# AdaLN transformer block with linear attention and top-2 low-rank experts

A Trainium2 kernel in raw Bass, and a series of changes to it. Each change is traced through the code, then its result is given.

The kernel walks `NT` token tiles of 128 rows, first building modulation vectors, keys, values, queries and per-batch key-value sums, then applying attention and a top-2 mixture of experts tile by tile. SP moves data, Pool computes inverse square roots, key sums and gated output weights, ACT applies exponentials and rounds operands to a high part, DVE normalises and forms most of the low parts, and PE multiplies and transposes. SBUF buffers sit at fixed offsets and many share bytes with an earlier use, while PSUM work goes to eight named banks. Each engine has its own instruction stream with `Fori` loops, and ordering between engines comes from counting semaphores, most with an expected value computed from the tile number.

## The inputs

The reference program's inputs, by name, type and shape:

~~~text
L0_attn_x: float32 [2, 1024, 512]
L0_attn_cos: float32 [1024, 32]
L0_attn_sin: float32 [1024, 32]
L0_attn_Wq: float32 [512, 512]
L0_attn_Wk: float32 [512, 512]
L0_attn_Wv: float32 [512, 512]
L0_attn_Wo: float32 [512, 512]
L0_ffn_router_w: float32 [512, 8]
L0_ffn_Wa: float32 [8, 512, 128]
L0_ffn_Wb: float32 [8, 128, 512]
L0_c: float32 [2, 512]
L0_wmod: float32 [512, 3072]
~~~

## The kernel

This version passes the check below. Parts that the changes do not touch are left out, as marked.

~~~python
from contextlib import ExitStack
import concourse.bass as bass
from concourse import mybir
ALU = mybir.AluOpType
ACT = mybir.ActivationFunctionType
AX = mybir.AxisListType
F32 = mybir.dt.float32
F32R = mybir.dt.float32r
U32 = mybir.dt.uint32
P = 128
LN_EPS = 1e-5
DEN_EPS = 1e-6
NORM_FLOOR = 1e-12
GATE_FLOOR = 0.25
KB = 1024
CA, SA, SB, CB, GA, GB = range(6)
IN_WMOD = [1, 0, 3, 4, 2, 5]
Q, K, V = range(3)
def adaln_block(nc, x, c_cols, wq, wk, wv, wo, router, wa, wb, wmod, out):
    TOK, C = x.shape
    B = c_cols.shape[2]
    E, R, _ = wb.shape
    KC = C // P
    NT = TOK // P
    TB = NT // B
    DH = 32
    H = C // DH
    NB = E * R // C
    EPB = E // NB
# ... lines 30 to 32 left out
    def chunked(w):
        return w.rearrange("(k p) n -> p k n", p=P)
    BASE = 16512
    ROW = C * 4
    WQKV_AT = BASE
    WO_AT = WQKV_AT + 2 * 3 * KC * ROW
    XQ_AT = WO_AT + KC * ROW
    U_AT = XQ_AT + NT * ROW
    WA_AT = U_AT + 2 * B * KC * ROW
    MODS_AT = WA_AT + 2 * KC * NB * ROW
    STAGE_AT = MODS_AT + 6 * B * ROW
    SMALL_AT = STAGE_AT + 13 * ROW
    def at(name, shape, dt, offset):
        return nc.alloc_sbuf_tensor_at(name, shape, dt, offset=offset)
    w_hi = at("w_hi", [P, 3, KC, C], F32R, WQKV_AT)
# ... lines 48 to 62 left out
    mods = at("mods", [P, 6, B, C], F32, MODS_AT)
    def stage(name, n, dt=F32, rows=1, shape=None):
        return at(name, shape or [P, rows * C], dt, STAGE_AT + n * ROW)
    h = stage("h", 0)
    hT_hi = stage("hT_hi", 1, F32R)
    hT_lo = stage("hT_lo", 2, F32R)
    exp_k, relu_k = stage("exp_k", 3), stage("relu_k", 4)
    exp_q, relu_q = stage("exp_q", 5), stage("relu_q", 6)
    k_sb, v_sb = stage("k_sb", 7), stage("v_sb", 8)
    k_acc = stage("k_acc", 9)
    kv_sb = stage("kv_sb", 10)
    mod_acc = [stage("mod_acc0", 11), stage("mod_acc1", 12)]
    gate_sign = at("gate_sign", [P, C], F32, STAGE_AT + 10 * ROW)
    qzT_hi, qzT_lo = stage("qzT_hi", 3, F32R), stage("qzT_lo", 4, F32R)
    s_sb = stage("s_sb", 7, rows=NB)
    q_ksum = at("q_ksum", [P, C], F32, MODS_AT + (SA * B + 0) * ROW)
    qz = at("qz", [P, C], F32, MODS_AT + (SA * B + 1) * ROW)
    square = at("square", [P, C], F32, MODS_AT + (GA * B + 0) * ROW)
    ffn = at("ffn", [P, C], F32, MODS_AT + (GA * B + 1) * ROW)
    small_end = [SMALL_AT]
    def small(name, shape, dt=F32):
        n = 1
        for d in shape[1:]:
            n *= d
        t = at(name, shape, dt, small_end[0])
        small_end[0] += -(-n * 4 // 32) * 32
        return t
# ... lines 90 to 123 left out
    with ExitStack() as ctx:
        banks = [ctx.enter_context(nc.psum_tensor(f"bank{n}", [P, C], F32)) for n in range(8)]
# ... lines 126 to 131 left out
        def sem(name):
            return ctx.enter_context(nc.semaphore(name))
# ... lines 134 to 166 left out
        def wait(eng, s, value):
            if not (isinstance(value, int) and value <= 0):
                eng.wait_ge(s, value)
        def wait_apart(eng, passed, s, value):
            wait(eng, s, value)
            if not isinstance(value, int):
                eng.sem_inc(passed, 1)
        def cols(j, width=P):
            return slice(j * width, (j + 1) * width)
        def f32(t):
            return t.bitcast(F32)
        LOGITS = 2 * P
        CONSTANTS = 6 + P // DH + E
# ... lines 180 to 182 left out
        def _(sp):
            def load_wmod(n):
                j = IN_WMOD[n]
                return sp.dma_start(wmod_raw[:, n, :, :], chunked(wmod[:, cols(j, C)]))
            def load_wo(b):
                return sp.dma_start(wo_f[:], chunked(wo)).then_inc(wo_in, 16)
# ... lines 189 to 203 left out
            def reload_x(n):
                sp.wait_ge(qz_ready, n + 1)
                sp.dma_start(xq[:, n, :], x_t[:, n, :]).then_inc(x_again, 16)
                wait_apart(sp, sp_passed, x_again, 16 * (n + 1))
            def store(n):
                sp.wait_ge(out_ready, n + 1)
                sp.dma_start(out_t[:, n, :], xq[:, n, :]).then_inc(out_done, 16)
# ... lines 211 to 213 left out
            LAG = 4
# ... lines 215 to 223 left out
        def _(pool):
# ... lines 225 to 228 left out
            pool.wait_ge(ident_ready, 1)
            pool.wait_ge(const_ready, CONSTANTS)
            def inverse_std(m):
                pool.wait_ge(stats_ready, m + 1)
                wait_apart(pool, pool_passed, h_ready, m)
                nc.gpsimd.tensor_scalar(var_eps[:], mean_var[:, 1:2], LN_EPS, None, ALU.add).then_inc(var_ready, 1)
                pool.wait_ge(var_ready, m + 1)
                nc.gpsimd.tensor_tensor(rstd[:], var_eps[:], minus_half[:], ALU.pow).then_inc(rstd_ready, 1)
            inverse_std(0)
            def add_k(i, first):
                pool.wait_ge(k_ready, i + 1)
                if first:
                    wait(pool, ksum_mm, i // TB)
                    nc.gpsimd.tensor_copy(k_acc[:], k_sb[:]).then_inc(k_added, 1)
                else:
                    pool.wait_ge(k_added, i)
                    nc.gpsimd.tensor_tensor(k_acc[:], k_acc[:], k_sb[:], ALU.add).then_inc(k_added, 1)
            def split_wa(t):
                here = cols(t, C) if isinstance(t, int) else bass.ts(t, C)
                hi, lo, src = (w[:].rearrange("p k n -> p (k n)")[:, here] for w in (wa_hi, wa_lo, wa_raw))
                nc.gpsimd.tensor_copy(hi, src).then_inc(wa_hi_ready, 1)
                wait_apart(pool, pool_passed, wa_hi_ready, t + 1)
                nc.gpsimd.tensor_tensor(lo, src, f32(hi), ALU.subtract).then_inc(wa_ready, 1)
            def gate_wo(b):
                pool.wait_ge(wo_in, 16 * (b + 1))
                pool.wait_ge(gates_ready, 2)
                nc.gpsimd.tensor_tensor(wo_f[:], wo_f[:], mods[:, GA, b, :].unsqueeze(1).broadcast_to((P, KC, C)),
                                        ALU.mult).then_inc(wo_gated, 1)
            for b in range(B):
                i = b * TB
                inverse_std(i + 1)
                add_k(i, True)
                if b == 1:
                    pool.wait_ge(wa_in, 16)
                    pool.wait_ge(mod_acc_ready, 6 * B)
                    split_wa(0)
                with pool.Fori(1, TB - 2) as t:
                    inverse_std(b * TB + t + 1)
                    add_k(b * TB + t, False)
                    if b == 1:
                        split_wa(t)
                for t in (TB - 2, TB - 1):
                    i = b * TB + t
                    if i + 1 < NT:
                        inverse_std(i + 1)
                    if t == TB - 2:
                        gate_wo(b)
                    add_k(i, False)
                    if b == 1:
                        split_wa(t)
            def inverse_norm(n):
                pool.wait_ge(sq_ready, n + 1)
                wait_apart(pool, pool_passed, logits_ready, n)
                nc.gpsimd.tensor_scalar(sq_floor[:], sq_sum[:], NORM_FLOOR * NORM_FLOOR, None, ALU.max).then_inc(sq_floored, 1)
                pool.wait_ge(sq_floored, n + 1)
                nc.gpsimd.tensor_tensor(inv_norm[:], sq_floor[:], minus_half[:], ALU.pow).then_inc(norm_ready, 1)
            def add_ffn(n):
                pool.wait_ge(ffn_ready, n + 1)
                nc.gpsimd.tensor_tensor(xq[:, n, :], xq[:, n, :], ffn[:], ALU.add).then_inc(out_ready, 1)
            def step(i, has_prev, has_next):
                if has_next:
                    inverse_std(NT + i + 1)
                    inverse_norm(i + 1)
                if has_prev:
                    add_ffn(i - 1)
# ... lines 294 to 302 left out
        def _(act):
            act.wait_ge(c_in, 16)
            nc.scalar.activation(exp_c[:], c_sb[:], ACT.Exp, scale=-1.0).then_inc(c_exp, 1)
            def split_w(j):
                act.wait_ge(w_in[j], 16)
                nc.scalar.activation(w_hi[:, j, :, :], raw[:, j, :, :], ACT.Copy).then_inc(w_hi_ready, 1)
            def spread_mod(u, bank, n, b):
                wait_apart(act, act_passed, mod_mm, u + 1)
                nc.scalar.activation(mods[:, n, b, :], mod_ps[bank][:], ACT.Identity,
                                     bias=mod_bias[:, bass.ds(n, 1)]).then_inc(mod_ready, 1)
            def split_hT(m, last_read=None):
                act.wait_ge(h_transposed, m + 1)
                if last_read is not None:
                    act.wait_ge(*last_read)
                nc.scalar.activation(hT_hi[:], hT_ps[:], ACT.Copy).then_inc(hT_hi_ready, 1)
# ... lines 318 to 324 left out
            def phi_parts_k(i):
                act.wait_ge(k_mm, i + 1)
                wait(act, k_ready, i)
                nc.scalar.activation(exp_k[:], k_ps[:], ACT.Exp)
                nc.scalar.activation(relu_k[:], k_ps[:], ACT.Relu).then_inc(k_parts, 1)
            def copy_v(i):
                act.wait_ge(v_mm, i + 1)
                wait(act, kv_mm, i)
                nc.scalar.activation(v_sb[:], v_ps[:], ACT.Copy).then_inc(v_ready, 1)
            def phi_parts_q(i):
                act.wait_ge(q_mm, i + 1)
                wait(act, q_ready, i)
                nc.scalar.activation(exp_q[:], q_ps[:], ACT.Exp)
                nc.scalar.activation(relu_q[:], q_ps[:], ACT.Relu).then_inc(q_parts, 1)
            def tile(i, u=None, n=None):
                phi_parts_k(i)
                if u is not None:
                    for e in range(B):
                        spread_mod(u + e, e, *(n[e] if isinstance(n, list) else (n, e)))
                copy_v(i)
                split_hT(i + 1, (q_mm, i + 1))
                phi_parts_q(i)
            def sum_k_out(b):
                act.wait_ge(ksum_mm, b + 1)
                act.wait_ge(h_ready, (b + 1) * TB)
                nc.scalar.activation(mods[:, CA, b, :], ksum_ps[:], ACT.Copy).then_inc(ksum_ready, 1)
            def split_m(b):
                for j in range(KC):
                    act.wait_ge(m_mm, b * KC + j + 1)
                    nc.scalar.activation(m_hi[:, b, j, :], m_ps[b][j][:], ACT.Copy).then_inc(m_hi_ready, 1)
            tile(0)
            tile(1, 2, [(CA, 1), (SA, 1)])
# ... lines 357 to 362 left out
            with act.Fori(TB, NT - 1) as i:
                tile(i)
            def split_qz(n):
                act.wait_ge(qz_transposed, n + 1)
                wait(act, attn_mm, n)
                nc.scalar.activation(qzT_hi[:], t_ps[:], ACT.Copy).then_inc(qzT_hi_ready, 1)
            def square_sum(n):
                act.wait_ge(h_ready, NT + n + 1)
                wait(act, norm_ready, n)
                nc.scalar.activation(square[:], h[:], ACT.Square, accum_out=sq_sum[:]).then_inc(sq_ready, 1)
            def weights(i):
                act.wait_ge(logit_T_mm, i + 1)
                nc.scalar.activation(logits_T[:], logit_ps[0:2 * E, 0:P], ACT.Copy).then_inc(logits_T_ready, 1)
                act.wait_ge(top2_step, TOP2 * i + 4)
                nc.scalar.activation(ratio[:], gap[:], ACT.Exp).then_inc(ratio_ready, 1)
            def split_sT(i):
                act.wait_ge(s_transposed, i + 1)
                for j in range(NB):
                    last = nc.scalar.activation(sT_hi[:, j * EPB:(j + 1) * EPB, :], sT_ps[j][:], ACT.Copy)
                last.then_inc(sT_hi_ready, 1)
            def first_step():
                weights(0)
                square_sum(1)
                split_qz(2)
                split_sT(0)
                split_hT(NT + 1)
            def step(i, has_next, has_second):
                weights(i)
                if has_second:
                    split_qz(i + 2)
                if has_next:
                    square_sum(i + 1)
                    split_hT(NT + i + 1)
                split_sT(i)
            phi_parts_k(NT - 1)
            copy_v(NT - 1)
            act.wait_ge(k_ready, NT)
            split_qz(0)
            phi_parts_q(NT - 1)
            sum_k_out(1)
            split_qz(1)
            split_m(1)
            square_sum(0)
            split_hT(NT)
            first_step()
            act.wait_ge(wb_in, 16)
            for g in range(2):
                e = slice(g * E // 2, (g + 1) * E // 2)
                nc.scalar.activation(wb_hi[:, e, :], wb_raw[:, e, :], ACT.Copy).then_inc(wb_hi_ready, 1)
            with act.Fori(1, NT - 3) as i:
                step(i, True, True)
            for i in range(NT - 3, NT):
                step(i, i + 1 < NT, i + 2 < NT)
        @block.vector
        def _(dve):
            nc.vector.memset(head_mask[:], 0.0).then_inc(const_ready, 1)
            dve.wait_ge(const_ready, 1)
            for j in range(P // DH):
                nc.vector.memset(head_mask[cols(j, DH), cols(j, DH)], 1.0).then_inc(const_ready, 1)
            nc.vector.memset(ones[:], 1.0).then_inc(const_ready, 1)
            nc.vector.memset(minus_half[:], -0.5).then_inc(const_ready, 1)
# ... lines 424 to 430 left out
            dve.wait_ge(c_exp, 1)
            nc.vector.tensor_scalar(exp_c[:], exp_c[:], 1.0, None, ALU.add).then_inc(silu_step, 1)
            dve.wait_ge(silu_step, 1)
            nc.vector.reciprocal(exp_c[:], exp_c[:]).then_inc(silu_step, 1)
            dve.wait_ge(silu_step, 2)
            nc.vector.tensor_tensor(silu_c[:], exp_c[:], c_sb[:], ALU.mult).then_inc(silu_ready, 1)
            dve.wait_ge(silu_ready, 1)
            def mod_sum(u, bank, n, b):
                acc = mod_acc[bank]
                wait(dve, mod_mm, u - 1)
                nc.vector.tensor_scalar(acc[:], wmod_raw[:, n, 0, :], silu_c[:, 0, b:b + 1], None,
                                        ALU.mult).then_inc(mod_step, 1)
                for k in range(1, KC):
                    dve.wait_ge(mod_step, (KC - 1) * u + k)
                    last = nc.vector.scalar_tensor_tensor(out=acc[:], in0=wmod_raw[:, n, k, :], scalar=silu_c[:, k, b:b + 1],
                                                          in1=acc[:], op0=ALU.mult, op1=ALU.add)
                    last.then_inc(mod_step if k < KC - 1 else mod_acc_ready, 1)
            def floor_gate(g, n, b):
                gate = mods[:, n, b, :]
                nc.vector.tensor_scalar(gate_sign[:], gate, 0.0, 2.0, ALU.is_ge, ALU.mult).then_inc(gate_step, 1)
                dve.wait_ge(gate_step, 3 * g + 1)
                nc.vector.tensor_scalar(gate_sign[:], gate_sign[:], -1.0, None, ALU.add).then_inc(gate_step, 1)
                dve.wait_ge(gate_step, 3 * g + 2)
                nc.vector.tensor_tensor(gate, gate, gate_sign[:], ALU.mult).then_inc(gate_step, 1)
                dve.wait_ge(gate_step, 3 * g + 3)
                nc.vector.scalar_tensor_tensor(out=gate, in0=gate, scalar=GATE_FLOOR, in1=gate_sign[:],
                                               op0=ALU.max, op1=ALU.mult).then_inc(gates_ready, 1)
                dve.wait_ge(gates_ready, g + 1)
            def statistics(m, src):
                nc.vector.bn_stats(out=bn6[:], in_=src).then_inc(bn_ready, 1)
                dve.wait_ge(bn_ready, m + 1)
                wait_apart(dve, dve_passed, rstd_ready, m)
                nc.vector.bn_aggr(out=mean_var[:], in_=bn6[:]).then_inc(stats_ready, 1)
                dve.wait_ge(stats_ready, m + 1)
            def modulate(m, src, scale, shift):
                wait(dve, h_transposed, m)
                nc.vector.scalar_tensor_tensor(out=h[:], in0=src, scalar=mean_var[:, 0:1], in1=scale,
                                               op0=ALU.subtract, op1=ALU.mult).then_inc(scaled_ready, 1)
                dve.wait_ge(scaled_ready, m + 1)
                dve.wait_ge(rstd_ready, m + 1)
                nc.vector.scalar_tensor_tensor(out=h[:], in0=h[:], scalar=rstd[:, 0:1], in1=shift,
                                               op0=ALU.mult, op1=ALU.add).then_inc(h_ready, 1)
            def rest_of_hT(m):
                dve.wait_ge(hT_hi_ready, m + 1)
                nc.vector.tensor_tensor(hT_lo[:], hT_ps[:], f32(hT_hi[:]), ALU.subtract).then_inc(hT_lo_ready, 1)
            def rest_of_w(j, n):
                dve.wait_ge(w_hi_ready, n + 1)
                nc.vector.tensor_tensor(w_lo[:, j, :, :], raw[:, j, :, :], f32(w_hi[:, j, :, :]),
                                        ALU.subtract).then_inc(w_lo_ready, 1)
# ... lines 480 to 483 left out
            statistics(0, xq[:, 0, :])
            dve.wait_ge(mod_ready, 2)
            modulate(0, xq[:, 0, :], mods[:, CA, 0, :], mods[:, SA, 0, :])
            rest_of_w(K, 0)
# ... lines 488 to 490 left out
            def next_norm(i, b):
                statistics(i, xq[:, i, :])
                modulate(i, xq[:, i, :], mods[:, CA, b, :], mods[:, SA, b, :])
            def phi_k(i):
                dve.wait_ge(k_parts, i + 1)
                wait(dve, k_added, i)
                wait(dve, kv_mm, i)
                nc.vector.scalar_tensor_tensor(out=k_sb[:], in0=exp_k[:], scalar=1.0, in1=relu_k[:],
                                               op0=ALU.min, op1=ALU.add).then_inc(k_ready, 1)
            def phi_q(i):
                dve.wait_ge(q_parts, i + 1)
                nc.vector.scalar_tensor_tensor(out=xq[:, i, :], in0=exp_q[:], scalar=1.0, in1=relu_q[:],
                                               op0=ALU.min, op1=ALU.add).then_inc(q_ready, 1)
            def tile(i, b, u=None, n=None, gates=None):
                next_norm(i + 1, b)
                units = [] if u is None else [(u + e, e, *(n[e] if isinstance(n, list) else (n, e))) for e in range(B)]
                if units:
                    mod_sum(*units[0])
                if gates is not None:
                    dve.wait_ge(mod_ready, B * (gates + GA + 1))
                    floor_gate(B * gates, gates + GA, 0)
                phi_k(i)
                if units:
                    mod_sum(*units[1])
                if gates is not None:
                    floor_gate(B * gates + 1, gates + GA, 1)
                rest_of_hT(i + 1)
                phi_q(i)
            def mask_kv(b):
                dve.wait_ge(kv_mm, (b + 1) * TB)
                wait(dve, m_mm, b * KC)
                nc.vector.tensor_tensor(kv_sb[:].rearrange("p (j e) -> p j e", e=P),
                                        kv_ps[:].rearrange("p (j e) -> p j e", e=P),
                                        head_mask[:].unsqueeze(1).broadcast_to((P, KC, P)),
                                        ALU.mult).then_inc(kv_ready, 1)
            def rest_of_m(b):
                for j in range(KC):
                    dve.wait_ge(m_hi_ready, b * KC + j + 1)
                    nc.vector.tensor_tensor(m_lo[:, b, j, :], m_ps[b][j][:], f32(m_hi[:, b, j, :]),
                                            ALU.subtract).then_inc(m_ready, 1)
            dve.wait_ge(x_in[1], 16)
            tile(0, 0, 2, [(CA, 1), (SA, 1)])
            dve.wait_ge(wmod_in[2], 16 * 4)
            with dve.Fori(1, 5) as t:
                tile(t, 0, 2 * t + 2, t + 1)
            for g in range(2):
                tile(TB - 3 + g, 0, gates=g)
            dve.wait_ge(router_in, 16)
            nc.vector.tensor_copy(router_2[:, :, 0:E], router_raw[:]).then_inc(router_hi_ready, 1)
            dve.wait_ge(router_hi_ready, 1)
            nc.vector.tensor_tensor(router_2[:, :, E:2 * E], router_raw[:], f32(router_2[:, :, 0:E]),
                                    ALU.subtract).then_inc(router_ready, 1)
            dve.wait_ge(x_in[2], 16)
            tile(TB - 1, 1)
            mask_kv(0)
            rest_of_m(0)
            with dve.Fori(TB, NT - 1) as i:
                tile(i, 1)
            def normalise_q(n):
                ksum = mods[:, CA, n // TB, :]
                wait(dve, q_ksum_ready, n)
                nc.vector.tensor_tensor(q_ksum[:], xq[:, n, :], ksum, ALU.mult).then_inc(q_ksum_ready, 1)
                dve.wait_ge(q_ksum_ready, n + 1)
                nc.vector.tensor_reduce(den[:], q_ksum[:].rearrange("p (h d) -> p h d", d=DH), AX.X,
                                        ALU.add).then_inc(den_step, 1)
                dve.wait_ge(den_step, 3 * n + 1)
                nc.vector.tensor_scalar(den_eps[:], den[:], DEN_EPS, None, ALU.add).then_inc(den_step, 1)
                dve.wait_ge(den_step, 3 * n + 2)
                nc.vector.reciprocal(z[:], den_eps[:]).then_inc(den_step, 1)
                dve.wait_ge(den_step, 3 * n + 3)
                wait(dve, qz_transposed, n)
                nc.vector.tensor_tensor(qz[:].rearrange("p (h d) -> p h d", d=DH),
                                        xq[:, n, :].rearrange("p (h d) -> p h d", d=DH),
                                        z[:].unsqueeze(2).broadcast_to((P, H, DH)), ALU.mult).then_inc(qz_ready, 1)
            def rest_of_qz(n):
                dve.wait_ge(qzT_hi_ready, n + 1)
                nc.vector.tensor_tensor(qzT_lo[:], t_ps[:], f32(qzT_hi[:]), ALU.subtract).then_inc(qzT_lo_ready, 1)
            def add_attention(n):
                dve.wait_ge(attn_mm, n + 1)
                dve.wait_ge(x_again, 16 * (n + 1))
                nc.vector.tensor_tensor(xq[:, n, :], xq[:, n, :], attn_ps[:], ALU.add).then_inc(x1_ready, 1)
                wait_apart(dve, dve_passed, x1_ready, n + 1)
            def norm_2(n, between=None):
                b = n // TB
                statistics(NT + n, xq[:, n, :])
                if between is not None:
                    rest_of_qz(between)
                wait(dve, sq_ready, n)
                modulate(NT + n, xq[:, n, :], mods[:, CB, b, :], mods[:, SB, b, :])
            def top2(n):
                base = TOP2 * n
                dve.wait_ge(logit_mm, n + 1)
                dve.wait_ge(norm_ready, n + 1)
                nc.vector.tensor_scalar(logit_lo[:], logit_ps[:, LOGITS + E:LOGITS + 2 * E], inv_norm[:, 0:1], None,
                                        ALU.mult).then_inc(top2_step, 1)
                dve.wait_ge(top2_step, base + 1)
                nc.vector.scalar_tensor_tensor(out=logits[:], in0=logit_ps[:, LOGITS:LOGITS + E], scalar=inv_norm[:, 0:1],
                                               in1=logit_lo[:], op0=ALU.mult, op1=ALU.add).then_inc(logits_ready, 1)
                wait_apart(dve, dve_passed, logits_ready, n + 1)
                nc.vector.max(out=top[:], in_=logits[:]).then_inc(top2_step, 1)
                wait_apart(dve, dve_passed, top2_step, base + 2)
                nc.vector.max_index(top_at[:], top[:], logits[:]).then_inc(top2_step, 1)
                dve.wait_ge(top2_step, base + 3)
                nc.vector.tensor_tensor(gap[:], top[:, 1:2], top[:, 0:1], ALU.subtract).then_inc(top2_step, 1)
                nc.vector.tensor_copy(top_at_f[:], top_at[:, 0:2]).then_inc(top2_step, 1)
                dve.wait_ge(ratio_ready, n + 1)
                nc.vector.tensor_scalar(ratio_1[:], ratio[:], 1.0, None, ALU.add).then_inc(top2_step, 1)
                dve.wait_ge(top2_step, base + 6)
                nc.vector.reciprocal(weight[:, 0:1], ratio_1[:]).then_inc(top2_step, 1)
                dve.wait_ge(top2_step, base + 7)
                nc.vector.tensor_tensor(weight[:, 1:2], ratio[:], weight[:, 0:1], ALU.mult).then_inc(top2_step, 1)
                dve.wait_ge(top2_step, base + 8)
                nc.vector.tensor_scalar(combine_0[:], expert_no[:], top_at_f[:, 0:1], weight[:, 0:1],
                                        ALU.is_equal, ALU.mult)
                nc.vector.tensor_scalar(combine_1[:], expert_no[:], top_at_f[:, 1:2], weight[:, 1:2],
                                        ALU.is_equal, ALU.mult).then_inc(top2_step, 1)
                dve.wait_ge(top2_step, base + 9)
                nc.vector.tensor_tensor(combine[:], combine_0[:], combine_1[:], ALU.add).then_inc(top2_step, 1)
                dve.wait_ge(top2_step, base + 10)
            def scale_up(n):
                dve.wait_ge(up_mm, n + 1)
                wait(dve, s_transposed, n)
                for j in range(NB):
                    last = nc.vector.tensor_tensor(
                        s_sb[:, cols(j, C)].rearrange("p (e r) -> p e r", r=R),
                        up_ps[j][:].rearrange("p (e r) -> p e r", r=R),
                        combine[:, j * EPB:(j + 1) * EPB].unsqueeze(2).broadcast_to((P, EPB, R)), ALU.mult)
                last.then_inc(s_ready, 1)
            def rest_of_s(n):
                dve.wait_ge(sT_hi_ready, n + 1)
                for j in range(NB):
                    last = nc.vector.tensor_tensor(sT_lo[:, j * EPB:(j + 1) * EPB, :],
                                                   sT_ps[j][:].rearrange("p (e t) -> p e t", t=P),
                                                   f32(sT_hi[:, j * EPB:(j + 1) * EPB, :]), ALU.subtract)
                last.then_inc(sT_lo_ready, 1)
            def gate_ffn(n):
                dve.wait_ge(ffn_mm, n + 1)
                wait(dve, out_ready, n)
                nc.vector.tensor_tensor(ffn[:], ffn_ps[:], mods[:, GB, n // TB, :], ALU.mult).then_inc(ffn_ready, 1)
            def step(i, has_prev, has_next, has_second, has_third):
                top2(i)
                scale_up(i)
                if has_next:
                    add_attention(i + 1)
                    norm_2(i + 1, i + 2 if has_second else None)
                if has_prev:
                    gate_ffn(i - 1)
                if has_next:
                    rest_of_hT(NT + i + 1)
                if has_third:
                    normalise_q(i + 3)
                rest_of_s(i)
            dve.wait_ge(ksum_ready, 1)
            normalise_q(0)
            phi_k(NT - 1)
            rest_of_qz(0)
            phi_q(NT - 1)
            mask_kv(1)
            normalise_q(1)
            add_attention(0)
            norm_2(0, 1)
            rest_of_m(1)
            rest_of_hT(NT)
            add_attention(1)
            norm_2(1)
            normalise_q(2)
            top2(0)
            scale_up(0)
            rest_of_qz(2)
            rest_of_s(0)
            rest_of_hT(NT + 1)
            normalise_q(3)
            for g in range(2):
                e = slice(g * E // 2, (g + 1) * E // 2)
                dve.wait_ge(wb_hi_ready, g + 1)
                nc.vector.tensor_tensor(wb_lo[:, e, :], wb_raw[:, e, :], f32(wb_hi[:, e, :]),
                                        ALU.subtract).then_inc(wb_ready, 1)
            dve.wait_ge(ksum_ready, B)
            step(1, True, True, True, True)
            with dve.Fori(2, NT - 3) as i:
                step(i, True, True, True, True)
# ... lines 672 to 675 left out
        def _(pe):
            mm = nc.tensor.matmul
            def sum_mod(u, bank):
                pe.wait_ge(mod_acc_ready, u + 1)
                wait(pe, mod_ready, u - 1)
                mm(mod_ps[bank][:], ones[:], mod_acc[bank][:], start=True, stop=True).then_inc(mod_mm, 1)
            def transpose_h(m):
                pe.wait_ge(h_ready, m + 1)
                for k in range(KC):
                    last = nc.tensor.transpose(hT_ps[:, cols(k)], h[:, cols(k)], ident[:])
                last.then_inc(h_transposed, 1)
            def project(dst, hi, lo, w_hi_of, w_lo_of, hi_ready=None, lo_ready=None):
                for k in range(KC):
                    mm(dst, hi[:, cols(k)], w_hi_of(k), start=(k == 0), stop=False)
                    mm(dst, hi[:, cols(k)], w_lo_of(k), start=False, stop=False)
                if lo_ready is not None:
                    pe.wait_ge(*lo_ready)
                for k in range(KC):
                    last = mm(dst, lo[:, cols(k)], w_hi_of(k), start=False, stop=(k == KC - 1))
                return last
            def project_h(j, dst, lo_ready=None):
                return project(dst[:], hT_hi, hT_lo, lambda k: w_hi[:, j, k, :], lambda k: w_lo[:, j, k, :], lo_ready=lo_ready)
            pe.wait_ge(const_ready, CONSTANTS)
# ... lines 699 to 702 left out
            def times_k(i):
                pe.wait_ge(hT_hi_ready, i + 1)
                wait(pe, k_parts, i)
                if isinstance(i, int) and i == 0:
                    pe.wait_ge(w_lo_ready, 1)
                project_h(K, k_ps, (hT_lo_ready, i + 1)).then_inc(k_mm, 1)
            def times_v(i):
                wait(pe, v_ready, i)
                if isinstance(i, int) and i == 0:
                    pe.wait_ge(w_lo_ready, 2)
                project_h(V, v_ps).then_inc(v_mm, 1)
            def times_q(i):
                wait(pe, q_parts, i)
                if isinstance(i, int) and i == 0:
                    pe.wait_ge(w_lo_ready, 3)
                project_h(Q, q_ps).then_inc(q_mm, 1)
            def add_kv(i, t):
                pe.wait_ge(k_ready, i + 1)
                pe.wait_ge(v_ready, i + 1)
                if t == 0:
                    wait(pe, kv_ready, i // TB)
                    wait(pe, m_ready, i // TB * KC)
                for j in range(KC):
                    last = mm(kv_ps[:, cols(j)], v_sb[:, cols(j)], k_sb[:, cols(j)],
                              start=(t == 0 and j == 0), stop=(t == TB - 1), skip_group_check=True)
                last.then_inc(kv_mm, 1)
            def tile(i, t=None, u=None):
                times_k(i)
                if u is not None:
                    for e in range(B):
                        sum_mod(u + e, e)
                times_v(i)
                transpose_h(i + 1)
                if isinstance(i, int) and i == TB:
                    pe.wait_ge(m_ready, KC)
                times_q(i)
                add_kv(i, t)
            def sum_k(b):
                pe.wait_ge(k_added, (b + 1) * TB)
                wait(pe, ksum_ready, b)
                mm(ksum_ps[:], ones[:], k_acc[:], start=True, stop=True).then_inc(ksum_mm, 1)
            def make_m(b):
                pe.wait_ge(wo_gated, b + 1)
                pe.wait_ge(q_parts, (b + 1) * TB)
                pe.wait_ge(v_ready, (b + 1) * TB)
                pe.wait_ge(kv_ready, b + 1)
                wait(pe, m_ready, b * KC)
                for j in range(KC):
                    mm(m_ps[b][j][:], kv_sb[:, cols(j)], wo_f[:, j, :], start=True, stop=True).then_inc(m_mm, 1)
            tile(0, 0)
            tile(1, 1, 2)
# ... lines 754 to 762 left out
            def transpose_qz(n, bank_read):
                pe.wait_ge(qz_ready, n + 1)
                if bank_read is not None:
                    pe.wait_ge(*bank_read)
                for k in range(KC):
                    last = nc.tensor.transpose(t_ps[:, cols(k)], qz[:, cols(k)], ident[:])
                last.then_inc(qz_transposed, 1)
            def attention(n):
                b = n // TB
                pe.wait_ge(qzT_hi_ready, n + 1)
                wait(pe, x1_ready, n)
                project(attn_ps[:], qzT_hi, qzT_lo, lambda k: m_hi[:, b, k, :], lambda k: m_lo[:, b, k, :],
                        lo_ready=(qzT_lo_ready, n + 1)).then_inc(attn_mm, 1)
            def experts_up(i):
                pe.wait_ge(hT_hi_ready, NT + i + 1)
                wait(pe, logits_ready, i)
                wait(pe, s_ready, i)
                for k in range(KC):
                    for j in range(NB):
                        mm(up_ps[j][:], hT_hi[:, cols(k)], wa_hi[:, k, cols(j, C)], start=(k == 0), stop=False)
                        mm(up_ps[j][:], hT_hi[:, cols(k)], wa_lo[:, k, cols(j, C)], start=False, stop=False)
                    if k == 1:
                        pe.wait_ge(hT_lo_ready, NT + i + 1)
                        for c in range(KC):
                            for part in (hT_hi, hT_lo):
                                last = mm(logit_ps[0:2 * E, 0:P], router_2[:, c, :], part[:, cols(c)],
                                          start=(c == 0 and part is hT_hi), stop=(c == KC - 1 and part is hT_lo))
                        last.then_inc(logit_T_mm, 1)
                wait_apart(pe, pe_passed, logits_T_ready, i + 1)
                nc.tensor.transpose(logit_ps[:, LOGITS:LOGITS + 2 * E], logits_T[:], ident[0:2 * E, 0:2 * E]).then_inc(logit_mm, 1)
                for k in range(KC):
                    for j in range(NB):
                        last = mm(up_ps[j][:], hT_lo[:, cols(k)], wa_hi[:, k, cols(j, C)], start=False, stop=(k == KC - 1))
                last.then_inc(up_mm, 1)
            def experts_down(n):
                pe.wait_ge(sT_hi_ready, n + 1)
                wait(pe, ffn_ready, n)
                for e in range(E):
                    mm(ffn_ps[:], sT_hi[:, e, :], wb_hi[:, e, :], start=(e == 0), stop=False)
                    mm(ffn_ps[:], sT_hi[:, e, :], wb_lo[:, e, :], start=False, stop=False)
                pe.wait_ge(sT_lo_ready, n + 1)
                for e in range(E):
                    last = mm(ffn_ps[:], sT_lo[:, e, :], wb_hi[:, e, :], start=False, stop=(e == E - 1))
                last.then_inc(ffn_mm, 1)
            def transpose_s(i):
                pe.wait_ge(s_ready, i + 1)
                wait(pe, sT_lo_ready, i)
                for e in range(E):
                    last = nc.tensor.transpose(sT_ps[e // EPB][:, cols(e % EPB)], s_sb[:, cols(e)], ident[:])
                last.then_inc(s_transposed, 1)
            def first_step():
                experts_up(0)
                transpose_qz(2, (hT_lo_ready, NT + 1))
                transpose_s(0)
                pe.wait_ge(qzT_lo_ready, 3)
                transpose_h(NT + 1)
            def step(i, has_prev, has_next, has_second):
                experts_up(i)
                if has_second:
                    transpose_qz(i + 2, (hT_lo_ready, NT + i + 1))
                if has_next:
                    attention(i + 1)
                if has_prev:
                    if isinstance(i, int) and i == 1:
                        pe.wait_ge(wb_ready, 2)
                    experts_down(i - 1)
                if has_next:
                    if has_second:
                        pe.wait_ge(qzT_lo_ready, i + 3)
                    transpose_h(NT + i + 1)
                transpose_s(i)
            times_k(NT - 1)
            times_v(NT - 1)
            transpose_qz(0, (hT_lo_ready, NT))
            times_q(NT - 1)
            add_kv(NT - 1, TB - 1)
            sum_k(1)
            pe.wait_ge(m_ready, KC)
            pe.wait_ge(q_parts, NT)
            attention(0)
            transpose_qz(1, (qzT_lo_ready, 1))
            make_m(1)
            pe.wait_ge(qzT_lo_ready, 2)
            transpose_h(NT)
            attention(1)
            pe.wait_ge(router_ready, 1)
            pe.wait_ge(wa_ready, TB)
            pe.wait_ge(m_ready, B * KC)
            first_step()
            step(1, True, True, True)
            with pe.Fori(2, NT - 3) as i:
                step(i, True, True, True)
            for i in range(NT - 3, NT):
                step(i, True, i + 1 < NT, i + 2 < NT)
            experts_down(NT - 1)
def kernel(L0_attn_x, L0_attn_cos, L0_attn_sin, L0_attn_Wq, L0_attn_Wk, L0_attn_Wv, L0_attn_Wo,
           L0_ffn_router_w, L0_ffn_Wa, L0_ffn_Wb, L0_c, L0_wmod):
    import concourse.bacc as bacc
    import numpy as np
    from concourse.bass_utils import run_bass_kernel_spmd
    def dense(a):
        return np.ascontiguousarray(a)
# ... lines 865 to 881 left out
    args = [nc.dram_tensor(name, a.shape, mybir.dt.from_np(a.dtype), kind="ExternalInput").ap()
            for name, a in arrays.items()]
    out = nc.dram_tensor("out", arrays["x"].shape, F32, kind="ExternalOutput").ap()
# ... lines 885 to 888 left out
~~~

## The check

Each version is built for the chip and then run in the instruction-level simulator with its race detector on. The run must end, and the outputs must be finite and agree with the reference within bounds. A version can fail by a data race (a PSUM bank conflict among them), a semaphore race, a deadlock, NaN or inf, wrong values, a read of memory that it has not written, or a refusal by the build. The simulator fills memory that was never written with NaN and refuses most reads of bytes that still belong to an earlier tile.

## Change 1, to the kernel above

~~~diff
--- before.py
+++ after.py
@@ -370,30 +370,20 @@
                 act.wait_ge(h_ready, NT + n + 1)
                 wait(act, norm_ready, n)
                 nc.scalar.activation(square[:], h[:], ACT.Square, accum_out=sq_sum[:]).then_inc(sq_ready, 1)
-            def weights(i):
+            def step(i, has_next, has_second):
                 act.wait_ge(logit_T_mm, i + 1)
                 nc.scalar.activation(logits_T[:], logit_ps[0:2 * E, 0:P], ACT.Copy).then_inc(logits_T_ready, 1)
                 act.wait_ge(top2_step, TOP2 * i + 4)
                 nc.scalar.activation(ratio[:], gap[:], ACT.Exp).then_inc(ratio_ready, 1)
-            def split_sT(i):
-                act.wait_ge(s_transposed, i + 1)
-                for j in range(NB):
-                    last = nc.scalar.activation(sT_hi[:, j * EPB:(j + 1) * EPB, :], sT_ps[j][:], ACT.Copy)
-                last.then_inc(sT_hi_ready, 1)
-            def first_step():
-                weights(0)
-                square_sum(1)
-                split_qz(2)
-                split_sT(0)
-                split_hT(NT + 1)
-            def step(i, has_next, has_second):
-                weights(i)
                 if has_second:
                     split_qz(i + 2)
                 if has_next:
                     square_sum(i + 1)
                     split_hT(NT + i + 1)
-                split_sT(i)
+                act.wait_ge(s_transposed, i + 1)
+                for j in range(NB):
+                    last = nc.scalar.activation(sT_hi[:, j * EPB:(j + 1) * EPB, :], sT_ps[j][:], ACT.Copy)
+                last.then_inc(sT_hi_ready, 1)
             phi_parts_k(NT - 1)
             copy_v(NT - 1)
             act.wait_ge(k_ready, NT)
@@ -404,7 +394,7 @@
             split_m(1)
             square_sum(0)
             split_hT(NT)
-            first_step()
+            step(0, True, True)
             act.wait_ge(wb_in, 16)
             for g in range(2):
                 e = slice(g * E // 2, (g + 1) * E // 2)
@@ -629,16 +619,16 @@
                 nc.vector.tensor_tensor(ffn[:], ffn_ps[:], mods[:, GB, n // TB, :], ALU.mult).then_inc(ffn_ready, 1)
             def step(i, has_prev, has_next, has_second, has_third):
                 top2(i)
-                scale_up(i)
                 if has_next:
                     add_attention(i + 1)
                     norm_2(i + 1, i + 2 if has_second else None)
+                scale_up(i)
                 if has_prev:
                     gate_ffn(i - 1)
+                if has_third:
+                    normalise_q(i + 3)
                 if has_next:
                     rest_of_hT(NT + i + 1)
-                if has_third:
-                    normalise_q(i + 3)
                 rest_of_s(i)
             dve.wait_ge(ksum_ready, 1)
             normalise_q(0)
@@ -650,16 +640,9 @@
             add_attention(0)
             norm_2(0, 1)
             rest_of_m(1)
+            normalise_q(2)
             rest_of_hT(NT)
-            add_attention(1)
-            norm_2(1)
-            normalise_q(2)
-            top2(0)
-            scale_up(0)
-            rest_of_qz(2)
-            rest_of_s(0)
-            rest_of_hT(NT + 1)
-            normalise_q(3)
+            step(0, False, True, True, True)
             for g in range(2):
                 e = slice(g * E // 2, (g + 1) * E // 2)
                 dve.wait_ge(wb_hi_ready, g + 1)
@@ -781,19 +764,18 @@
                     for j in range(NB):
                         mm(up_ps[j][:], hT_hi[:, cols(k)], wa_hi[:, k, cols(j, C)], start=(k == 0), stop=False)
                         mm(up_ps[j][:], hT_hi[:, cols(k)], wa_lo[:, k, cols(j, C)], start=False, stop=False)
-                    if k == 1:
-                        pe.wait_ge(hT_lo_ready, NT + i + 1)
-                        for c in range(KC):
-                            for part in (hT_hi, hT_lo):
-                                last = mm(logit_ps[0:2 * E, 0:P], router_2[:, c, :], part[:, cols(c)],
-                                          start=(c == 0 and part is hT_hi), stop=(c == KC - 1 and part is hT_lo))
-                        last.then_inc(logit_T_mm, 1)
-                wait_apart(pe, pe_passed, logits_T_ready, i + 1)
-                nc.tensor.transpose(logit_ps[:, LOGITS:LOGITS + 2 * E], logits_T[:], ident[0:2 * E, 0:2 * E]).then_inc(logit_mm, 1)
+                pe.wait_ge(hT_lo_ready, NT + i + 1)
+                for k in range(KC):
+                    for part in (hT_hi, hT_lo):
+                        last = mm(logit_ps[0:2 * E, 0:P], router_2[:, k, :], part[:, cols(k)],
+                                  start=(k == 0 and part is hT_hi), stop=(k == KC - 1 and part is hT_lo))
+                last.then_inc(logit_T_mm, 1)
                 for k in range(KC):
                     for j in range(NB):
                         last = mm(up_ps[j][:], hT_lo[:, cols(k)], wa_hi[:, k, cols(j, C)], start=False, stop=(k == KC - 1))
                 last.then_inc(up_mm, 1)
+                wait_apart(pe, pe_passed, logits_T_ready, i + 1)
+                nc.tensor.transpose(logit_ps[:, LOGITS:LOGITS + 2 * E], logits_T[:], ident[0:2 * E, 0:2 * E]).then_inc(logit_mm, 1)
             def experts_down(n):
                 pe.wait_ge(sT_hi_ready, n + 1)
                 wait(pe, ffn_ready, n)
@@ -844,11 +826,10 @@
             make_m(1)
             pe.wait_ge(qzT_lo_ready, 2)
             transpose_h(NT)
-            attention(1)
             pe.wait_ge(router_ready, 1)
             pe.wait_ge(wa_ready, TB)
             pe.wait_ge(m_ready, B * KC)
-            first_step()
+            step(0, False, True, True)
             step(1, True, True, True)
             with pe.Fori(2, NT - 3) as i:
                 step(i, True, True, True)
~~~

The first tile's special order on ACT, DVE and PE becomes an ordinary `step(0, ...)`, while `scale_up`, `normalise_q`, the router matmuls and the logit transpose move within their steps. Two things are to be checked: whether every wait in the three engines' `step(0, ...)` is met by work not queued behind it, and whether `up_ps` keeps tile `i` until the later `scale_up(i)` has read it.

DVE's `top2(0)` needs `logit_mm` 1 from PE's `experts_up(0)`, whose low-part input `rest_of_hT(NT)` is queued before the step. `rest_of_qz(2)`, inside `norm_2(1, 2)`, needs ACT's `split_qz(2)`, hence `qz_transposed` 3 and `attn_mm` 2. PE's `transpose_qz(2, ...)` takes `qz_ready` 3 from `normalise_q(2)`, and `attention(1)` takes `qzT_lo_ready` 2; DVE raises both before the step. `modulate` then raises `h_ready` to `NT + 2`, which frees `square_sum(1)`, `transpose_h(NT + 1)` and `split_hT(NT + 1)`. `scale_up(0)` stands before `rest_of_s(0)`, so `transpose_s(0)` and ACT's sT copy can raise `sT_hi_ready`. `normalise_q(3)` waits for `qz_transposed` 3, already reached. No wait has its source queued behind it.

`experts_up(i)` passes `wait(pe, s_ready, i)` before its first matmul into `up_ps`. `s_ready` rises once per tile, on the last multiply of `scale_up`, and DVE's queue is strict FIFO. Tile `i + 1` therefore enters `up_ps` only after `scale_up(i)` has read tile `i`, wherever in the step that call stands.

Verdict: it passes the check.

Result: the version passed the check.

## Change 2, to the kernel above

~~~diff
--- before.py
+++ after.py
@@ -393,7 +393,10 @@
                 if has_next:
                     square_sum(i + 1)
                     split_hT(NT + i + 1)
-                split_sT(i)
+                act.wait_ge(s_transposed, i + 1)
+                for j in range(NB):
+                    last = nc.scalar.activation(sT_hi[:, j * EPB:(j + 1) * EPB, :], sT_ps[j][:], ACT.Copy)
+                last.then_inc(sT_hi_ready, 1)
             phi_parts_k(NT - 1)
             copy_v(NT - 1)
             act.wait_ge(k_ready, NT)
@@ -404,7 +407,7 @@
             split_m(1)
             square_sum(0)
             split_hT(NT)
-            first_step()
+            step(0, True, True)
             act.wait_ge(wb_in, 16)
             for g in range(2):
                 e = slice(g * E // 2, (g + 1) * E // 2)
~~~

ACT handles its first expert tile with `step(0, True, True)` in place of `first_step()`, and the body of `split_sT` is written out inside `step`. Two things are to be checked: whether ACT's order `split_qz(2)`, `square_sum(1)`, `split_hT(NT + 1)`, sT copy fits the unchanged PE and DVE first-tile orders without a wait cycle, and whether `hT_hi` is overwritten only after `experts_up(0)` has read it.

ACT's `split_qz(2)` needs `qz_transposed` 3 from PE's `transpose_qz(2, ...)`, directly after `experts_up(0)`, and `attn_mm` 2 from `attention(1)`, queued before `first_step()`. `square_sum(1)` needs `h_ready` `NT + 2`, which DVE raises in `norm_2(1)` before `top2(0)`. `split_hT(NT + 1)` needs PE's `transpose_h(NT + 1)`, which stands behind `transpose_s(0)` and `qzT_lo_ready` 3. Those come from `scale_up(0)` and `rest_of_qz(2)`; the latter needs only `split_qz(2)`, already past on ACT. The sT copy is now last. DVE's `rest_of_s(0)` waits for it, but DVE has by then done everything that PE's `transpose_h(NT + 1)` needs. The chain closes no circle.

`split_hT(NT + 1)` overwrites `hT_hi` after `h_transposed` reaches `NT + 2`. That increment sits on the last transpose of `transpose_h(NT + 1)`, which PE issues after all of `experts_up(0)`. The Trainium skill (TensorE: Matmul & The Clock Gate) states that matmuls complete in program order, and a transpose is one, so every read of `hT_hi` for tile 0 is finished.

Verdict: it passes the check.

Result: the version passed the check.

## Change 3, on top of change 1

~~~diff
--- before.py
+++ after.py
@@ -72,7 +72,7 @@
     k_acc = stage("k_acc", 9)
     kv_sb = stage("kv_sb", 10)
     mod_acc = [stage("mod_acc0", 11), stage("mod_acc1", 12)]
-    gate_sign = at("gate_sign", [P, C], F32, STAGE_AT + 10 * ROW)
+    gate_sign, gate_mag = mod_acc
     qzT_hi, qzT_lo = stage("qzT_hi", 3, F32R), stage("qzT_lo", 4, F32R)
     s_sb = stage("s_sb", 7, rows=NB)
     q_ksum = at("q_ksum", [P, C], F32, MODS_AT + (SA * B + 0) * ROW)
@@ -262,20 +262,18 @@
                     pool.wait_ge(wa_in, 16)
                     pool.wait_ge(mod_acc_ready, 6 * B)
                     split_wa(0)
-                with pool.Fori(1, TB - 2) as t:
+                with pool.Fori(1, TB - 1) as t:
                     inverse_std(b * TB + t + 1)
                     add_k(b * TB + t, False)
                     if b == 1:
                         split_wa(t)
-                for t in (TB - 2, TB - 1):
-                    i = b * TB + t
-                    if i + 1 < NT:
-                        inverse_std(i + 1)
-                    if t == TB - 2:
-                        gate_wo(b)
-                    add_k(i, False)
-                    if b == 1:
-                        split_wa(t)
+                i = b * TB + TB - 1
+                if i + 1 < NT:
+                    inverse_std(i + 1)
+                gate_wo(b)
+                add_k(i, False)
+                if b == 1:
+                    split_wa(TB - 1)
             def inverse_norm(n):
                 pool.wait_ge(sq_ready, n + 1)
                 wait_apart(pool, pool_passed, logits_ready, n)
@@ -441,9 +439,9 @@
                 dve.wait_ge(gate_step, 3 * g + 1)
                 nc.vector.tensor_scalar(gate_sign[:], gate_sign[:], -1.0, None, ALU.add).then_inc(gate_step, 1)
                 dve.wait_ge(gate_step, 3 * g + 2)
-                nc.vector.tensor_tensor(gate, gate, gate_sign[:], ALU.mult).then_inc(gate_step, 1)
+                nc.vector.tensor_tensor(gate_mag[:], gate, gate_sign[:], ALU.mult).then_inc(gate_step, 1)
                 dve.wait_ge(gate_step, 3 * g + 3)
-                nc.vector.scalar_tensor_tensor(out=gate, in0=gate, scalar=GATE_FLOOR, in1=gate_sign[:],
+                nc.vector.scalar_tensor_tensor(out=gate, in0=gate_mag[:], scalar=GATE_FLOOR, in1=gate_sign[:],
                                                op0=ALU.max, op1=ALU.mult).then_inc(gates_ready, 1)
                 dve.wait_ge(gates_ready, g + 1)
             def statistics(m, src):
@@ -792,12 +790,6 @@
                 for e in range(E):
                     last = nc.tensor.transpose(sT_ps[e // EPB][:, cols(e % EPB)], s_sb[:, cols(e)], ident[:])
                 last.then_inc(s_transposed, 1)
-            def first_step():
-                experts_up(0)
-                transpose_qz(2, (hT_lo_ready, NT + 1))
-                transpose_s(0)
-                pe.wait_ge(qzT_lo_ready, 3)
-                transpose_h(NT + 1)
             def step(i, has_prev, has_next, has_second):
                 experts_up(i)
                 if has_second:
~~~

`gate_sign` and a new `gate_mag` take over the two `mod_acc` buffers, `gate_wo(b)` moves to the pool's last tile of each batch, and PE's `first_step` is deleted. Two things are to be checked: whether PE's last `sum_mod` reads of `mod_acc` are complete before `floor_gate` writes there, and whether `gate_wo(b)` at its new position raises `wo_gated` without a wait cycle.

With B = 2 there are 12 modulation units, and DVE makes units 10 and 11 in `tile(4, ...)`, since `u` is `2 * t + 2`. PE runs one tile behind: DVE's `tile(0, 0, 2, ...)` makes units 2 and 3, and PE's `tile(1, 1, 2)` consumes them. At that lag `sum_mod(10, 0)` belongs to PE's tile 5, after `times_k(5)`.

DVE's tile `TB - 3` = 5 carries `gates=0` and waits for `mod_ready` 2 * (0 + 4 + 1) = 10, which covers units 0 to 9. Its other passed waits, `q_parts` 5 and `h_transposed` 6, reach only PE's tile 4. `floor_gate` then writes `gate_sign`, now `mod_acc[0]`, while `sum_mod(10, 0)` can still be reading that buffer. This is a data race. `gate_mag` over `mod_acc[1]` is exposed to `sum_mod(11, 1)` in the same way, two instructions later.

The new place of `gate_wo(0)` closes no circle: `gates_ready` 2 comes from DVE's tile 5, and Pool's `inverse_std(TB)` stands ahead of it.

Verdict: it fails with a data race.

Result: the version failed with a data race.

~~~text
RaceCondition: Single-core race (core 0)
WRITE(mod_acc0_77) without proper synchronization with prior op READ(mod_acc0_77) which is PE instruction #247, but this WRITE is only synchronized with PE instructions through #230.
Prior Instruction I-1709 :  PE Matmult wait:S[mod_ready]>=R[PE_tmp_1706] out=[dt.float32@bank6_set:[[512, 128], [1, 512]]] in=[dt.float32@mod_acc0_77_set:[[512, 128], [1, 512]], dt.float32@ones_87_set:[[128, 128], [1, 128]]] start_tensor_calc=True stop_tensor_calc=True tile_size=(128, 128) tile_position=(0, 0)  update:S[mod_mm]++1
[cut]
~~~

## Change 4, on top of change 1

~~~diff
--- before.py
+++ after.py
@@ -72,7 +72,7 @@
     k_acc = stage("k_acc", 9)
     kv_sb = stage("kv_sb", 10)
     mod_acc = [stage("mod_acc0", 11), stage("mod_acc1", 12)]
-    gate_sign = at("gate_sign", [P, C], F32, STAGE_AT + 10 * ROW)
+    gate_sign, gate_mag = mod_acc
     qzT_hi, qzT_lo = stage("qzT_hi", 3, F32R), stage("qzT_lo", 4, F32R)
     s_sb = stage("s_sb", 7, rows=NB)
     q_ksum = at("q_ksum", [P, C], F32, MODS_AT + (SA * B + 0) * ROW)
@@ -262,20 +262,18 @@
                     pool.wait_ge(wa_in, 16)
                     pool.wait_ge(mod_acc_ready, 6 * B)
                     split_wa(0)
-                with pool.Fori(1, TB - 2) as t:
+                with pool.Fori(1, TB - 1) as t:
                     inverse_std(b * TB + t + 1)
                     add_k(b * TB + t, False)
                     if b == 1:
                         split_wa(t)
-                for t in (TB - 2, TB - 1):
-                    i = b * TB + t
-                    if i + 1 < NT:
-                        inverse_std(i + 1)
-                    if t == TB - 2:
-                        gate_wo(b)
-                    add_k(i, False)
-                    if b == 1:
-                        split_wa(t)
+                i = b * TB + TB - 1
+                if i + 1 < NT:
+                    inverse_std(i + 1)
+                gate_wo(b)
+                add_k(i, False)
+                if b == 1:
+                    split_wa(TB - 1)
             def inverse_norm(n):
                 pool.wait_ge(sq_ready, n + 1)
                 wait_apart(pool, pool_passed, logits_ready, n)
@@ -441,9 +439,9 @@
                 dve.wait_ge(gate_step, 3 * g + 1)
                 nc.vector.tensor_scalar(gate_sign[:], gate_sign[:], -1.0, None, ALU.add).then_inc(gate_step, 1)
                 dve.wait_ge(gate_step, 3 * g + 2)
-                nc.vector.tensor_tensor(gate, gate, gate_sign[:], ALU.mult).then_inc(gate_step, 1)
+                nc.vector.tensor_tensor(gate_mag[:], gate, gate_sign[:], ALU.mult).then_inc(gate_step, 1)
                 dve.wait_ge(gate_step, 3 * g + 3)
-                nc.vector.scalar_tensor_tensor(out=gate, in0=gate, scalar=GATE_FLOOR, in1=gate_sign[:],
+                nc.vector.scalar_tensor_tensor(out=gate, in0=gate_mag[:], scalar=GATE_FLOOR, in1=gate_sign[:],
                                                op0=ALU.max, op1=ALU.mult).then_inc(gates_ready, 1)
                 dve.wait_ge(gates_ready, g + 1)
             def statistics(m, src):
@@ -491,19 +489,14 @@
                 dve.wait_ge(q_parts, i + 1)
                 nc.vector.scalar_tensor_tensor(out=xq[:, i, :], in0=exp_q[:], scalar=1.0, in1=relu_q[:],
                                                op0=ALU.min, op1=ALU.add).then_inc(q_ready, 1)
-            def tile(i, b, u=None, n=None, gates=None):
+            def tile(i, b, u=None, n=None):
                 next_norm(i + 1, b)
                 units = [] if u is None else [(u + e, e, *(n[e] if isinstance(n, list) else (n, e))) for e in range(B)]
                 if units:
                     mod_sum(*units[0])
-                if gates is not None:
-                    dve.wait_ge(mod_ready, B * (gates + GA + 1))
-                    floor_gate(B * gates, gates + GA, 0)
                 phi_k(i)
                 if units:
                     mod_sum(*units[1])
-                if gates is not None:
-                    floor_gate(B * gates + 1, gates + GA, 1)
                 rest_of_hT(i + 1)
                 phi_q(i)
             def mask_kv(b):
@@ -523,8 +516,12 @@
             dve.wait_ge(wmod_in[2], 16 * 4)
             with dve.Fori(1, 5) as t:
                 tile(t, 0, 2 * t + 2, t + 1)
-            for g in range(2):
-                tile(TB - 3 + g, 0, gates=g)
+            with dve.Fori(5, TB - 1) as t:
+                tile(t, 0)
+                dve.wait_ge(mod_ready, 6 * B)
+                for e in range(B):
+                    floor_gate(B * (t - 5) + e, t - 5 + GA, e)
+                dve.sem_inc(dve_passed, 1)
             dve.wait_ge(router_in, 16)
             nc.vector.tensor_copy(router_2[:, :, 0:E], router_raw[:]).then_inc(router_hi_ready, 1)
             dve.wait_ge(router_hi_ready, 1)
@@ -619,10 +616,11 @@
                 nc.vector.tensor_tensor(ffn[:], ffn_ps[:], mods[:, GB, n // TB, :], ALU.mult).then_inc(ffn_ready, 1)
             def step(i, has_prev, has_next, has_second, has_third):
                 top2(i)
+                scale_up(i)
                 if has_next:
                     add_attention(i + 1)
+                if has_next:
                     norm_2(i + 1, i + 2 if has_second else None)
-                scale_up(i)
                 if has_prev:
                     gate_ffn(i - 1)
                 if has_third:
@@ -792,12 +790,6 @@
                 for e in range(E):
                     last = nc.tensor.transpose(sT_ps[e // EPB][:, cols(e % EPB)], s_sb[:, cols(e)], ident[:])
                 last.then_inc(s_transposed, 1)
-            def first_step():
-                experts_up(0)
-                transpose_qz(2, (hT_lo_ready, NT + 1))
-                transpose_s(0)
-                pe.wait_ge(qzT_lo_ready, 3)
-                transpose_h(NT + 1)
             def step(i, has_prev, has_next, has_second):
                 experts_up(i)
                 if has_second:
@@ -805,8 +797,6 @@
                 if has_next:
                     attention(i + 1)
                 if has_prev:
-                    if isinstance(i, int) and i == 1:
-                        pe.wait_ge(wb_ready, 2)
                     experts_down(i - 1)
                 if has_next:
                     if has_second:
@@ -830,6 +820,7 @@
             pe.wait_ge(wa_ready, TB)
             pe.wait_ge(m_ready, B * KC)
             step(0, False, True, True)
+            pe.wait_ge(wb_ready, 2)
             step(1, True, True, True)
             with pe.Fori(2, NT - 3) as i:
                 step(i, True, True, True)
~~~

Gate flooring moves into a DVE `Fori` with scratch in `mod_acc`, `gate_wo` and `scale_up` move, PE's `wb_ready` wait precedes `step(1, ...)`, and `first_step` goes. Two things are to be checked: whether `floor_gate` touches `mod_acc` only after PE's last `sum_mod` and feeds `gate_wo` without a cycle, and whether `wb_ready` reaches 2 without any work from PE's `step(1, ...)`.

`floor_gate` now runs after `tile(t, 0)` for t = 5 and 6, behind `dve.wait_ge(mod_ready, 6 * B)`, which is 12. ACT raises the twelfth count after `mod_mm` 12, on PE's `sum_mod(11, 1)`. Matmuls complete in order, so both buffers have been read when `gate_sign` and `gate_mag` are written. Units 10 and 11 are made in `tile(4, ...)`, earlier on DVE. `gate_wo(0)` needs `gates_ready` 2, raised after DVE's tile 5. That tile needs `rstd_ready` 7 and `k_added` 5, from Pool's `Fori` trips, which precede `gate_wo(0)`. `inverse_std(TB)`, also ahead of it, needs `stats_ready` 9 from the head of DVE's `tile(TB - 1, 1)`, and `make_m(0)`, which waits for `wo_gated`, needs `kv_ready` 1 from behind that tile. There is no cycle.

DVE raises `wb_ready` twice right after its `step(0, ...)`, and ACT raises `wb_hi_ready` right after its own. Those steps need `logit_mm` 1, `up_mm` 1, `attn_mm` 2, `qz_transposed` 3, `h_transposed` `NT + 2` and `s_transposed` 1 from PE, all raised by the end of PE's `step(0, ...)`. The early `scale_up(0)` needs only `up_mm` 1, raised in `experts_up(0)`. ACT's copy also waits for `wb_in` from SP, a load that the diff does not touch. The wait is met before `step(1, ...)`.

Verdict: it passes the check.

Result: the version passed the check.

## Change 5, to the kernel above

~~~diff
--- before.py
+++ after.py
@@ -533,8 +533,12 @@
             dve.wait_ge(wmod_in[2], 16 * 4)
             with dve.Fori(1, 5) as t:
                 tile(t, 0, 2 * t + 2, t + 1)
-            for g in range(2):
-                tile(TB - 3 + g, 0, gates=g)
+            with dve.Fori(5, TB - 1) as t:
+                tile(t, 0)
+                dve.wait_ge(mod_ready, 6 * B)
+                for e in range(B):
+                    floor_gate(B * (t - 5) + e, t - 5 + GA, e)
+                dve.sem_inc(dve_passed, 1)
             dve.wait_ge(router_in, 16)
             nc.vector.tensor_copy(router_2[:, :, 0:E], router_raw[:]).then_inc(router_hi_ready, 1)
             dve.wait_ge(router_hi_ready, 1)
@@ -632,13 +636,14 @@
                 scale_up(i)
                 if has_next:
                     add_attention(i + 1)
+                if has_next:
                     norm_2(i + 1, i + 2 if has_second else None)
                 if has_prev:
                     gate_ffn(i - 1)
+                if has_third:
+                    normalise_q(i + 3)
                 if has_next:
                     rest_of_hT(NT + i + 1)
-                if has_third:
-                    normalise_q(i + 3)
                 rest_of_s(i)
             dve.wait_ge(ksum_ready, 1)
             normalise_q(0)
~~~

The two unrolled DVE tiles that floor the gates become a `Fori` flooring them after each tile, and `normalise_q(i + 3)` moves ahead of `rest_of_hT(NT + i + 1)`. Two things are to be checked: whether the loop-valued `gate_step` and `gates_ready` waits match the increments and each gate is floored once, and whether `normalise_q(i + 3)` needs nothing that depends on that `rest_of_hT`.

`Fori(5, TB - 1)` follows `Fori(1, 5)`; with TB = 8 it runs t = 5 and 6. `g` is 0, 1, then 2, 3, and each `floor_gate` raises `gate_step` three times, so the waits `3 * g + 1` to `3 * g + 3` step through 1 to 12 as the increments do, and `gates_ready` through 1 to 4. `t - 5 + GA` is `GA`, then `GB`, so the four gates are floored once each. `mod_ready` 12 covers all 12 units, the last of them made in DVE's earlier `tile(4, ...)`. Pool's `gate_wo(0)` needs `gates_ready` 2, raised after tile 5, which needs `rstd_ready` 7 and `k_added` 5 from Pool's trips before it.

`normalise_q(i + 3)` waits for DVE's own counts and for `qz_transposed` `i + 3`, raised by PE's `transpose_qz(i + 2, ...)`. That needs `qz_ready` `i + 3` from `normalise_q(i + 2)` and `hT_lo_ready` `NT + i + 1` from `rest_of_hT(NT + i)`, both queued in DVE's preceding step, or for i = 1 before the first `step` call. `rest_of_hT(NT + i + 1)` raises the next count, `NT + i + 2`, which this chain does not use.

Verdict: it passes the check.

Result: the version passed the check.
